# A change to a kernel

A Trainium2 kernel in raw Bass. Each change is traced through the code before it is run; then its result is given, and at the end why.

## The inputs

From the reference program:

~~~python
kernel_name = 'mk_cond_resid_d4_seqx_r4_8e9143'
~~~

The reference program's inputs, by name, type and shape:

~~~text
x: float32 [16, 256, 256]
itok_B_0_7: int32 [16]
condB_zX: float32 [16]
condB_zY: float32 [16]
condB_zR: float32 [16]
fside_BxSxS_0: float32 [16, 256, 256]
itok_B_18_1004: int32 [16]
itok_B_0_2: int32 [16]
L0_cond_weight: float32 [8, 256, 256]
L0_cond_bias: float32 [8, 256]
L2_cond_Wq: float32 [256, 256]
L2_cond_bq: float32 [256]
L2_cond_Wk: float32 [256, 256]
L2_cond_bk: float32 [256]
L2_cond_Wv: float32 [256, 256]
L2_cond_bv: float32 [256]
L2_cond_Wo: float32 [256, 256]
L2_cond_bo: float32 [256]
L2_cond_b_prev: float32 [1, 1, 256]
L2_cond_b_self: float32 [1, 1, 256]
L3_cond_wi: float32 [5, 256, 1024]
L3_cond_wo: float32 [5, 1024, 256]
L3_cond_swi: float32 [2, 256, 1024]
L3_cond_swo: float32 [2, 1024, 256]
L3_cond_g1: float32 [768, 256]
L3_cond_g2: float32 [256, 3]
~~~

## The kernel

This version passes the check below. Parts that the changes do not touch are left out, as marked.

~~~python
from contextlib import ExitStack
import numpy as np
import concourse.bass as bass
from concourse import mybir
ALU = mybir.AluOpType
ACT = mybir.ActivationFunctionType
F32 = mybir.dt.float32
F32R = mybir.dt.float32r
BF16 = mybir.dt.bfloat16
F16 = mybir.dt.float16
I32 = mybir.dt.int32
AX_X = mybir.AxisListType.X
P = 128
B = 16
S = 256
D = 256
C = D // P
H = 16
DH = D // H
SCALE = 1.0 / DH ** 0.5
HALF = H // 2
F = 1024
FC = F // P
NE = 3
CHOSEN = 2
STEPS = 4
LSTEPS = NE * STEPS
VW = 3 * DH + 1
ROWS_MAX = 3 * DH + 1
ROWS_EXP = ROWS_MAX + 2
MASKED = -1.0e30
EARLY = ["xT", "wT", "sT", "x1", "ks", "q", "lap", "vs"]
ATTENTION = (["kp", "vp", "self"] + [f"S{h}" for h in range(H)] + ["mT"] + [f"E{h}" for h in range(H)])
USES = EARLY + ATTENTION
USE = {name: n for n, name in enumerate(USES)}
NU = len(USES)
assert NU % 2 == 0
ACT_FREES = {"ks", "vs"} | {f"E{h}" for h in range(H)}
ACT_ORDER = [x for x in USES if x in ACT_FREES]
DVE_ORDER = [x for x in USES if x not in ACT_FREES]
HI_OF = {name: n + 1 for n, name in enumerate(["xT", "wT", "sT", "q", "kp"])}
NHI = len(HI_OF)
STEP = [("kp", ""), ("vp", "H0"), ("self", "H1 wi_part wo_load P0"), ("S1", "H2"), ("S3", "P1"), ("S5", "H3"),
        ("S7", "P2 wo_part0"), ("S9", "H4"), ("S11", "P3 wo_part1"), ("S13", "H5"), ("S15", "gate0 P4 wo_part2 H6"),
        ("mT", "P5 H7 P6 wo_part3"), ("E1", "H8"), ("E3", "P7"), ("E5", "H9"), ("E7", "gate1 P8"), ("E9", "half H10"),
        ("E11", "P9"), ("E12", "norm"), ("E13", "H11"), ("E15", "P10"),
        ("pvend", "att"), ("wT", "P11"), ("sT", "aT gate2"), ("x1", "react"), ("ks", "wo"), ("lap", "logits"),
        ("vs", "mix out0 out1")]
DVE_LATER = {"H2": "S2", "H3": "S6", "H4": "S10", "H5": "S14", "E9": "half", "gate2": "react", "wo": "mix"}
AFTER = {name: rest.split() for name, rest in STEP}
BODY = [x for stage in ATTENTION + ["pvend"] + EARLY for x in [stage] + AFTER.get(stage, [])]
DVE_BODY = list(BODY)
for name, later in DVE_LATER.items():
    DVE_BODY.remove(name)
    DVE_BODY.insert(DVE_BODY.index(later) + 1, name)
LAG = {x: 0 if x in EARLY + ["react"] else 1 if x in ATTENTION + ["pvend", "half", "norm", "att", "aT", "wo"] else 2 for x in BODY}
SHARED_AT = ["x1", "lap", "self", "S0"]
PARTS = 5
FIRST, LAST = 2, B
def in_turn(i, names=BODY):
    for name in names:
        if not isinstance(i, int) or 0 <= i - LAG[name] < B:
            yield name, i - LAG[name]
NPROB = 3
DVE_PARTS = [h for h in range(H) if h % 2]
N_LO_DVE = [sum(g in DVE_PARTS for g in range(h + 1)) for h in range(H)]
N_LO_POOL = [h + 1 - N_LO_DVE[h] for h in range(H)]
BQ, BK, BO, BV, B_PREV, B_SELF, NVEC = range(7)
LINKS = {"early": 5, "attention": 3 + H // 2, "wo": 2, "rest": 4}
def wait(eng, sem, per_turn, turn, n):
    value = turn * per_turn + n
    if isinstance(value, int) and value <= 0:
        return
    eng.wait_ge(sem, value)
def build(nc, x, side, seq_len, subject, label, z, w0, b0, wqkvo, vecs, wi, wo, swi, swo,
          g1, g2, consts, iota, out):
    with ExitStack() as ctx:
        def sb(name, shape, dt=F32):
            return ctx.enter_context(nc.sbuf_tensor(name, shape, dt))
        def bank(name):
            return ctx.enter_context(nc.psum_tensor(name, [P, 512], F32))
        def sem(name):
            return ctx.enter_context(nc.semaphore(name))
# ... lines 84 to 89 left out
        gate2 = sb("gate2", [P, C, 3])
# ... lines 91 to 93 left out
        vec = sb("vec", [P, C, NVEC])
        ebias = sb("ebias", [P, 3, C])
# ... lines 96 to 108 left out
        att = sb("att", [P, C, D])
# ... lines 110 to 118 left out
        react = sb("react", [P, C, S])
# ... lines 120 to 141 left out
        e_out = sb("e_out", [P, NE, C, S])
        gate_h = sb("gate_h", [P, C, P])
        gate_s = sb("gate_s", [P, 12 + C])
        out_nat = sb("out_nat", [P, C, D])
        mask_dram = nc.dram_tensor("mask_scratch", (B, S), F32R, kind="Internal").ap()
        front_bank = [bank("front0"), bank("front1")]
        pv_bank = [bank("pv0"), bank("pv1")]
        hid_bank = [bank("hid0"), bank("hid1")]
# ... lines 150 to 173 left out
        x3_split = sem("x3_split")
# ... lines 175 to 196 left out
        chosen_hi = sem("chosen_hi")
        hid_filled = sem("hid_filled")
        hid_hi_done = sem("hid_hi_done")
        hid_split = sem("hid_split")
        step_done = sem("step_done")
        e_out_done = sem("e_out_done")
        gate_done = sem("gate_done")
        gate_relu = sem("gate_relu")
        logits_done = sem("logits_done")
        logits_read = sem("logits_read")
        gate_exp = sem("gate_exp")
        gate_set = sem("gate_set")
        scaled = sem("scaled")
        x3_read = sem("x3_read")
        mix_link = sem("mix_link")
        mixed = sem("mixed")
        out_copied = sem("out_copied")
        stored = sem("stored")
        early_link = sem("early_link")
        attention_link = sem("attention_link")
        wo_link = sem("wo_link")
        rest_link = sem("rest_link")
        def front_psum(name):
            return front_bank[USE[name] % 2]
        def chunked(t):
            return t[:, :].rearrange("p (c t) -> p c t", c=C)
        def wait_filled(eng, i, name):
            wait(eng, filled, NU, i, USE[name] + 1)
        def wait_freed_dve(eng, i, name):
            wait(eng, freed_dve, len(DVE_ORDER), i, DVE_ORDER.index(name) + 1)
        def wait_freed_act(eng, i, name):
            wait(eng, freed_act, len(ACT_ORDER), i, ACT_ORDER.index(name) + 1)
        def wait_prob_split(eng, i, h):
            if h in DVE_PARTS:
                wait(eng, prob_split_dve, N_LO_DVE[-1], i, N_LO_DVE[h])
            elif h >= 0:
                wait(eng, prob_split_pool, N_LO_POOL[-1], i, N_LO_POOL[h])
        def expert_w(part, e):
            w_in = part[:, e, 0:C * F].rearrange("p (k f) -> p k f", k=C)
            w_out = part[:, e, C * F:2 * C * F].rearrange("p (f d) -> p f d", d=D)
            return w_in, w_out
        block = ctx.enter_context(nc.Block())
        @block.sync
        def _(sp):
            def load_x(b):
                sp.dma_start(x_nat[:, :, :], x[bass.ds(b, 1)].rearrange("o (n p) d -> p (o n) d", p=P)).then_inc(x_in, 16)
            def load_s(b):
                sp.dma_start(s_nat[:, :, :], side[bass.ds(b, 1)].rearrange("o (n p) d -> p (o n) d", p=P)).then_inc(s_in, 16)
            def chooser(row, b, count):
                return sp.value_load(row[0:1, bass.ds(b, 1)], min_val=0, max_val=count - 1)
            def load_w0(who):
                sp.dma_start(w0_nat[:, :, :], w0[bass.ds(who, 1)].rearrange("o (n p) h -> p (o n) h", p=P)).then_inc(w0_in, 16)
            def load_small(b, who):
                sp.dma_start(b0_sb[:, :], b0[bass.ds(who, 1)].rearrange("o p c -> (o p) c")).then_inc(small_in, 16)
                sp.dma_start(z_sb[:, :], z[bass.ds(b, 1)].to_broadcast([P, 3])).then_inc(small_in, 16)
            def load_wi(kind):
                sp.dma_start(raw[:, :].rearrange("p (k f) -> p k f", k=C),
                             wi[bass.ds(kind, 1)].rearrange("o (k p) f -> p (o k) f", p=P)).then_inc(raw_in, 16)
            def load_wo(kind):
                sp.dma_start(raw[:, :].rearrange("p (f d) -> p f d", d=D),
                             wo[bass.ds(kind, 1)].rearrange("o (f p) d -> p (o f) d", p=P)).then_inc(raw_in, 16)
            def load_shared(n):
                if n % 2 == 0:
                    sp.dma_start(raw[:, :].rearrange("p (k f) -> p k f", k=C),
                                 swi[n // 2].rearrange("(k p) f -> p k f", p=P)).then_inc(raw_in, 16)
                else:
                    sp.dma_start(raw[:, :].rearrange("p (f d) -> p f d", d=D),
                                 swo[n // 2].rearrange("(f p) d -> p f d", p=P)).then_inc(raw_in, 16)
            def place(rows, part, first_row, done):
                for e in range(2):
                    sp.dma_start(rows[64 * e + first_row:64 * e + first_row + DH, :, :].bitcast(F32),
                                 part[64 * e:64 * e + 64, :, :].bitcast(F32)).then_inc(done, 16)
            def stage(name, i):
                first = isinstance(i, int) and i == 0
                if name == "xT":
                    nxt = (i + 1) % B
                    wait_filled(sp, i, "xT")
                    load_x(nxt)
                    sp.dma_start(k_rows[3 * DH:64 + 3 * DH + 1:64, :, :].bitcast(F32),
                                 mask_dram[bass.ds(i, 1), :].bitcast(F32).unsqueeze(1).to_broadcast([2, HALF, S])
                                 ).then_inc(mask_placed, 16)
                elif name == "wT":
                    who = chooser(subject_sb, (i + 1) % B, w0.shape[0])
                    wait_filled(sp, i, "wT")
                    load_w0(who)
                elif name == "sT":
                    wait_filled(sp, i, "sT")
                    load_s((i + 1) % B)
                    if first:
                        sp.wait_ge(w_split, 1)
                        load_shared(1)
                elif name == "q":
                    wait(sp, hi_done, NHI, i, HI_OF["q"])
                    place(q_rows, p_hi, 0, q_placed)
                    place(q_rows, p_hi, 2 * DH, q_placed)
                elif name == "lap":
                    wait_freed_dve(sp, i, "q")
                    place(q_rows, p_lo, DH, q_placed)
                    who = chooser(subject_sb, (i + 1) % B, w0.shape[0])
                    wait(sp, x2_split, 1, i, 1)
                    load_small((i + 1) % B, who)
                    if first:
                        sp.wait_ge(w_split, 2)
                        load_shared(2)
                elif name == "kp":
                    wait(sp, hi_done, NHI, i, HI_OF["kp"])
                    place(k_rows, ak_hi, 0, k_placed)
                    place(k_rows, ak_hi, DH, k_placed)
                    wait_freed_dve(sp, i, "kp")
                    place(k_rows, ak_lo, 2 * DH, k_placed)
                elif name == "vp" and first:
                    sp.wait_ge(w_split, 3)
                    load_shared(3)
                elif name == "mT":
                    wait_freed_dve(sp, i, "mT")
                    for j in range(2):
                        row = ROWS_MAX + j
                        sp.dma_start(q_rows[row:64 + row + 1:64, :, :].bitcast(F32),
                                     max_rows[:, j, :].bitcast(F32)).then_inc(max_placed, 16)
                elif name == "E2":
                    kind = chooser(label_sb, i, wi.shape[0])
                    wait(sp, w_split, PARTS, i, 4)
                    load_wi(kind)
                elif name == "wo_load":
                    kind = chooser(label_sb, i, wo.shape[0])
                    wait(sp, w_split, PARTS, i, 5)
                    load_wo(kind)
                elif name == "out1":
                    wait(sp, out_copied, C, i, 2 * C)
                    sp.dma_start(out[bass.ds(i, 1)].rearrange("o (n p) d -> p (o n) d", p=P), out_nat[:, :, :]).then_inc(stored, 16)
            sp.dma_start(subject_sb[:, :], subject).then_inc(consts_in, 16)
            sp.dma_start(label_sb[:, :], label).then_inc(consts_in, 16)
            sp.dma_start(ident[:, :], consts[:, 0:P]).then_inc(consts_in, 16)
            load_x(0)
            sp.wait_ge(consts_in, 48)
            load_w0(chooser(subject_sb, 0, w0.shape[0]))
            load_s(0)
            load_small(0, chooser(subject_sb, 0, w0.shape[0]))
            for n in range(4):
                sp.dma_start(raw[:, n * C * D:(n + 1) * C * D].rearrange("p (k f) -> p k f", k=C),
                             wqkvo[n].rearrange("(k p) f -> p k f", p=P)).then_inc(lin_in, 16)
            sp.dma_start(vec[:, :, :], vecs).then_inc(consts_in, 16)
            sp.dma_start(e_out[:, 0, :, :].rearrange("p c t -> p (c t)"), consts[:, P:5 * P]).then_inc(consts_in, 16)
            sp.dma_start(head_ones[:, :], consts[:, 5 * P:5 * P + C * H]).then_inc(consts_in, 16)
            sp.dma_start(iota_sb[:, :], iota).then_inc(consts_in, 16)
            sp.dma_start(len_sb[:, :], seq_len).then_inc(consts_in, 16)
            sp.dma_start(gate1[:, :, :], g1.rearrange("(k p) f -> p k f", p=P)).then_inc(consts_in, 16)
            sp.dma_start(gate2[:, :, :], g2.rearrange("(k p) f -> p k f", p=P)).then_inc(consts_in, 16)
            sp.wait_ge(mask_set, 1)
            sp.dma_start(mask_dram.bitcast(F32), mask_rows.bitcast(F32)).then_inc(stored, 16)
            sp.wait_ge(stored, 16)
            sp.wait_ge(lin_split, 1)
            sp.wait_ge(bias_done, 1)
# ... lines 350 to 363 left out
            sp.wait_ge(small_in, 32 * (B + 1))
            sp.wait_ge(stored, 16 * (B + 1))
        @block.tensor
        def _(pe):
            def product(acc, w_hi, w_lo, a_hi, a_lo, first, last):
                nc.tensor.matmul(acc, w_hi, a_hi, start=first, stop=False)
                nc.tensor.matmul(acc, w_hi, a_lo, start=False, stop=False)
                return nc.tensor.matmul(acc, w_lo, a_hi, start=False, stop=last)
            def linear(n):
                return (lin_hi[:, n, :].rearrange("p (k f) -> p k f", k=C),
                        lin_lo[:, n, :].rearrange("p (k f) -> p k f", k=C))
            def feature_major(psum, w, a_hi, a_lo):
                for c in range(C):
                    for k in range(C):
                        last = product(psum[:, c * S:(c + 1) * S], w[0][:, k, c * P:(c + 1) * P],
                                       w[1][:, k, c * P:(c + 1) * P], a_hi[:, k, :], a_lo[:, k, :], k == 0, k == C - 1)
                return last
            def token_major(psum, w, a_hi, a_lo):
                for t in range(C):
                    for k in range(C):
                        last = product(psum[:, t * D:(t + 1) * D], a_hi[:, k, t * P:(t + 1) * P],
                                       a_lo[:, k, t * P:(t + 1) * P], w[0][:, k, :], w[1][:, k, :], k == 0, k == C - 1)
                return last
            def transposed(psum, src):
                for c in range(C):
                    for t in range(C):
                        last = nc.tensor.transpose(psum[:, c * S + t * P:c * S + (t + 1) * P],
                                                   src[:, t, c * P:(c + 1) * P], ident[:, :])
                return last
            def open_bank(i, name):
                u, seq = USE[name] - 2, i
                if u < 0:
                    u, seq = u + NU, i - 1
                (wait_freed_act if USES[u] in ACT_FREES else wait_freed_dve)(pe, seq, USES[u])
                return front_bank[USE[name] % 2]
            def attend(i, h):
                wait_prob_split(pe, i, h)
                if h == 0:
                    wait(pe, v_split, 1, i, 1)
                if h == HALF:
                    wait(pe, pv_freed, 2, i, 1)
                for t in range(C):
                    acc = pv_bank[t][:, (h % HALF) * VW:(h % HALF + 1) * VW]
                    for k in range(C):
                        at = k * S + t * P
                        nc.tensor.matmul(acc, prob_hi[:, h % NPROB, at:at + P], v_cols[:, k, h, :], start=(k == 0), stop=False)
                        last = nc.tensor.matmul(acc, prob_lo[:, h % NPROB, at:at + P], v_cols[:, k, h, :],
                                                start=False, stop=(k == C - 1))
                last.then_inc(pv_done, 1)
            def front(name, i):
                if name == "pvend":
                    attend(i, H - 2)
                    attend(i, H - 1)
                    return
                psum = open_bank(i, name)
                if name == "xT":
                    wait(pe, x_in, 16, i, 16)
                    last = transposed(psum, x_nat)
                elif name == "wT":
                    wait(pe, w0_in, 16, i, 16)
                    last = transposed(psum, w0_nat)
                elif name == "sT":
                    wait(pe, s_in, 16, i, 16)
                    last = transposed(psum, s_nat)
                elif name == "x1":
                    wait_freed_dve(pe, i, "wT")
                    last = feature_major(psum, (p_hi, p_lo), x_hi, x_lo)
                elif name == "ks":
                    wait_freed_dve(pe, i, "sT")
                    last = feature_major(psum, linear(1), s_hi, s_lo)
                elif name == "q":
# ... lines 435 to 458 left out
                elif name[0] == "S":
# ... lines 460 to 465 left out
                    for t in range(C):
                        last = nc.tensor.matmul(psum[:, t * S:(t + 1) * S], q_rows[at:at + ROWS_MAX, slot, t * P:(t + 1) * P],
                                                k_rows[at:at + ROWS_MAX, slot, :], start=True, stop=True)
                elif name == "mT":
                    wait(pe, max_done, 1, i, 1)
                    for t in range(C):
                        last = nc.tensor.transpose(psum[0:H, t * P:(t + 1) * P], s_max[:, t, :], ident[:, :])
                elif name[0] == "E":
                    h = int(name[1:])
                    if h == 0:
                        wait(pe, max_placed, 16 * 2, i, 16 * 2)
                    at, slot = 64 * (h // HALF), h % HALF
                    for k in range(C):
                        last = nc.tensor.matmul(psum[:, k * S:(k + 1) * S], k_rows[at:at + ROWS_EXP, slot, k * P:(k + 1) * P],
                                                q_rows[at:at + ROWS_EXP, slot, :], start=True, stop=True)
                last.then_inc(filled, 1)
                if name[0] == "E" and int(name[1:]) >= 2:
                    attend(i, int(name[1:]) - 2)
            def hidden(s, j):
                e = s // STEPS
                (hi, _), (lo, _) = expert_w(exp_hi, e), expert_w(exp_lo, e)
                if s == 0:
                    wait(pe, x3_split, 1, j, 1)
                    wait(pe, out_copied, C, j, C)
                    pe.wait_ge(w_split, 4)
                if s == CHOSEN * STEPS:
                    wait(pe, w_split, PARTS, j, 5)
                if s >= 2:
                    wait(pe, hid_split, LSTEPS, j, s - 1)
                psum = hid_bank[s % 2]
                for f in range(2):
                    at = (2 * (s % STEPS) + f) * P
                    for k in range(C):
                        last = product(psum[:, f * S:(f + 1) * S], hi[:, k, at:at + P], lo[:, k, at:at + P],
                                       x3_hi[:, k, :], x3_lo[:, k, :], k == 0, k == C - 1)
                last.then_inc(hid_filled, 1)
            def project(s, j):
                e = s // STEPS
                (_, hi), (_, lo) = expert_w(exp_hi, e), expert_w(exp_lo, e)
                wait(pe, hid_split, LSTEPS, j, s + 1)
                if s and s % STEPS == 0:
                    wait(pe, e_out_done, NE, j, e)
                for f in range(2):
                    n = 2 * (s % STEPS) + f
                    if e == CHOSEN and f == 0:
                        wait(pe, w_split, PARTS, j, 6 + s % STEPS)
                    for c in range(C):
# ... lines 513 to 516 left out
            def rest(name, j):
                if name == "aT":
                    wait(pe, att_done, 1, j, 1)
                    transposed(pv_bank[0], att).then_inc(att_turned, 1)
                elif name == "wo":
                    wait(pe, att_split, 1, j, 1)
                    feature_major(pv_bank[1], linear(3), ak_hi, ak_lo).then_inc(wo_done, 1)
                elif name[0] == "H":
                    hidden(int(name[1:]), j)
                elif name[0] == "P":
                    project(int(name[1:]), j)
                elif name[:-1] == "gate":
                    e = int(name[-1])
                    wait(pe, e_out_done, NE, j, e + 1)
                    for c in range(C):
                        for k in range(C):
                            last = nc.tensor.matmul(out_bank[c][:, S + e:S + e + 1], gate1[:, (e + 1) % NE * C + k, c * P:(c + 1) * P],
                                                    e_out[:, e, k, 0:1], start=(k == 0), stop=(k == C - 1))
                    if e == NE - 1:
                        last.then_inc(gate_done, 1)
                elif name == "logits":
                    wait(pe, gate_relu, 1, j, 1)
                    for c in range(C):
                        last = nc.tensor.matmul(out_bank[0][:, 0:3], gate_h[:, c, :], gate2[:, c, :],
                                                start=(c == 0), stop=(c == C - 1))
                    last.then_inc(logits_done, 1)
                elif name in ("out0", "out1"):
                    t = int(name[3])
                    if t == 0:
                        wait(pe, mixed, 1, j, 1)
                    wait(pe, hid_split, LSTEPS, j, LSTEPS - 1 + t)
                    for c in range(C):
                        last = nc.tensor.transpose(hid_bank[t][:, c * P:(c + 1) * P],
                                                   e_out[:, CHOSEN, c, t * P:(t + 1) * P], ident[:, :])
                    last.then_inc(hid_filled, 1)
            pe.wait_ge(lin_in, 64)
            pe.wait_ge(consts_in, 16 * 10)
            for c in range(C):
                for k in range(C):
                    at = k * D + c * P
                    nc.tensor.matmul(pv_bank[0][:, c:c + 1], raw[:, at:at + P], vec[:, k, B_SELF:B_SELF + 1],
                                     start=(k == 0), stop=(k == C - 1))
            for c in range(C):
                for k in range(C):
                    at = C * D + k * D + c * P
                    last = nc.tensor.matmul(pv_bank[0][:, 2 + 2 * c:4 + 2 * c], raw[:, at:at + P],
                                            vec[:, k, B_PREV:B_PREV + 2], start=(k == 0), stop=(k == C - 1))
            last.then_inc(bias_done, 1)
            pe.wait_ge(consts_set, 4)
            pe.wait_ge(lin_split, 1)
            def stage(name, seq):
                if name in USE or name == "pvend":
                    front(name, seq)
                else:
                    rest(name, seq)
            for i in range(FIRST):
                for name, seq in in_turn(i):
                    stage(name, seq)
            with pe.Fori(FIRST, LAST) as i:
                for name, seq in in_turn(i):
# ... lines 577 to 581 left out
        def _(act):
            def round_hi(i, name, dst, bias=None):
                wait_filled(act, i, name)
                psum = chunked(front_psum(name))
                if bias is None:
                    last = nc.scalar.activation(dst[:, :, :], psum, ACT.Copy)
                else:
                    for c in range(C):
                        last = nc.scalar.activation(dst[:, c, :], psum[:, c, :], ACT.Identity, bias=bias[:, c:c + 1])
                last.then_inc(hi_done, 1)
            def front(name, i):
# ... lines 593 to 598 left out
                elif name == "x1":
                    wait_freed_dve(act, i, name)
                    nc.scalar.activation(react[:, :, :], x1T[:, :, :], ACT.Identity, bias=z_mid[:, :], scale=z_neg[:, :]
                                         ).then_inc(react_done, 1)
                elif name == "ks":
                    wait_filled(act, i, name)
                    psum = chunked(front_psum(name))
                    for c in range(C):
# ... lines 607 to 612 left out
                elif name == "vs":
                    wait_filled(act, i, name)
                    nc.scalar.activation(v_self[:, :, :], chunked(front_psum(name)), ACT.Copy).then_inc(freed_act, 1)
                elif name == "vp":
                    wait_filled(act, i, name)
                    psum = chunked(front_psum(name))
                    for t in range(C):
                        last = nc.scalar.activation(v_cols[:, t, :, 0:DH], psum[:, t, :].rearrange("p (h d) -> p h d", d=DH), ACT.Copy)
                    last.then_inc(v_hi, 1)
                elif name == "mT":
                    wait(act, d_self_done, 1, i, 1)
                    nc.scalar.activation(p_self[:, :, :], d_self[:, :, :], ACT.Exp, scale=SCALE).then_inc(p_self_done, 1)
                elif name[0] == "E":
                    h = int(name[1:])
                    wait_filled(act, i, name)
                    if h >= NPROB:
                        wait_prob_split(act, i, h - NPROB)
                    psum = front_psum(name)
                    last = nc.scalar.activation(prob[:, h % NPROB, :], psum[:, :], ACT.Exp, scale=SCALE)
                    if h not in DVE_PARTS:
                        if h >= NPROB:
                            wait(act, pv_done, H, i, h - NPROB + 1)
                        last = nc.scalar.activation(prob_hi[:, h % NPROB, :], psum[:, :], ACT.Exp, scale=SCALE)
                    last.then_inc(freed_act, 1)
            def chosen_hi_part(first, last, loaded, j):
                wait(act, raw_in, 32, j, 16 * (4 + loaded))
                at = first % (C * F)
                nc.scalar.activation(exp_hi[:, CHOSEN, first:last], raw[:, at:at + last - first], ACT.Copy).then_inc(chosen_hi, 1)
            def keep_output(e, j):
                wait(act, step_done, LSTEPS, j, (e + 1) * STEPS)
                for c in range(C):
                    last = nc.scalar.activation(e_out[:, e, c, :], out_bank[c][:, 0:S], ACT.Copy)
                last.then_inc(e_out_done, 1)
            def rest(name, j):
                if name == "aT":
                    wait(act, att_turned, 1, j, 1)
                    wait(act, k_placed, 16 * 6, j, 16 * 6)
                    psum = chunked(pv_bank[0])
                    for c in range(C):
                        last = nc.scalar.activation(ak_hi[:, c, :], psum[:, c, :], ACT.Identity, bias=vec[:, c, BV:BV + 1])
                    last.then_inc(att_hi_done, 1)
                elif name == "wi_part":
                    chosen_hi_part(0, C * F, 1, j)
                elif name[:-1] == "wo_part":
                    n, size = int(name[-1]), C * F // STEPS
                    chosen_hi_part(C * F + n * size, C * F + (n + 1) * size, 2, j)
                elif name[0] == "H":
                    s = int(name[1:])
                    wait(act, hid_filled, LSTEPS + C, j, s + 1)
                    if s >= 2:
                        wait(act, step_done, LSTEPS, j, s - 1)
                    nc.scalar.activation(hid_hi[:, s % 2, :], hid_bank[s % 2][:, :], ACT.Relu).then_inc(hid_hi_done, 1)
                elif name[0] == "P" and int(name[1:]) % STEPS == STEPS - 1:
                    keep_output(int(name[1:]) // STEPS, j)
                elif name == "logits":
                    wait(act, logits_read, 1, j, 1)
                    nc.scalar.activation(gate_s[:, 4:7], gate_s[:, 1:4], ACT.Exp).then_inc(gate_exp, 1)
                elif name == "mix":
                    wait(act, gate_set, 1, j, 1)
                    for e in (CHOSEN, 0, 1):
                        n = 9 + (e + 1) % NE
                        nc.scalar.activation(e_out[:, e, :, :], e_out[:, e, :, :], ACT.Copy, scale=gate_s[:, n:n + 1]).then_inc(scaled, 1)
                elif name in ("out0", "out1"):
                    t = int(name[3])
                    wait(act, hid_filled, LSTEPS + C, j, LSTEPS + t + 1)
                    if t == 0:
                        wait(act, stored, 16, j, 16)
                    nc.scalar.activation(out_nat[:, t, :], hid_bank[t][:, 0:D], ACT.Copy).then_inc(out_copied, 1)
            act.wait_ge(consts_set, 4)
            act.wait_ge(rows_set, 3)
            def stage(name, seq):
                if name in USE:
                    front(name, seq)
                else:
                    rest(name, seq)
            for i in range(FIRST):
                for name, seq in in_turn(i):
                    stage(name, seq)
            with act.Fori(FIRST, LAST) as i:
                for name, seq in in_turn(i):
                    stage(name, seq)
            for i in range(LAST, B + 2):
                for name, seq in in_turn(i):
                    stage(name, seq)
        @block.vector
        def _(dve):
            link_sems = {"early": early_link, "attention": attention_link, "wo": wo_link, "rest": rest_link}
            linked = dict.fromkeys(LINKS, 0)
            def link(ins, stretch, seq):
                linked[stretch] += 1
                ins.then_inc(link_sems[stretch], 1)
                wait(dve, link_sems[stretch], LINKS[stretch], seq, linked[stretch])
            def lo_part(i, name, hi, lo, bias=None):
                wait(dve, hi_done, NHI, i, HI_OF[name])
                psum = chunked(front_psum(name))
                if bias is None:
                    return nc.vector.tensor_tensor(lo[:, :, :], psum, hi[:, :, :].bitcast(F32), ALU.subtract)
                for c in range(C):
                    last = nc.vector.scalar_tensor_tensor(lo[:, c, :], psum[:, c, :], bias[:, c:c + 1],
                                                          hi[:, c, :].bitcast(F32), ALU.add, ALU.subtract)
                return last
            def front(name, i):
                def linkf(ins):
                    link(ins, "early" if name in EARLY + ["react"] else "attention", i)
                def split(src, hi, lo):
                    linkf(nc.vector.tensor_copy(hi[:, :, :], src[:, :, :]))
                    return nc.vector.tensor_tensor(lo[:, :, :], src[:, :, :], hi[:, :, :].bitcast(F32), ALU.subtract)
# ... lines 720 to 745 left out
                elif name == "lap":
                    wait_filled(dve, i, name)
                    nc.vector.scalar_tensor_tensor(react[:, :, :], psum, z_sb[:, 0:1], react[:, :, :],
                                                   ALU.mult, ALU.add).then_inc(freed_dve, 1)
                    wait_freed_dve(dve, i, name)
                    split(react, x_hi, x_lo).then_inc(x2_split, 1)
                elif name == "q":
                    lo_part(i, name, p_hi, p_lo, ebias[:, 0, :]).then_inc(freed_dve, 1)
                elif name == "self":
                    wait_filled(dve, i, name)
                    nc.vector.tensor_copy(s_self[:, :, :], front_psum(name)[:, 0:C * H].rearrange("p (t h) -> p t h", h=H)
                                          ).then_inc(freed_dve, 1)
                elif name == "kp":
                    lo_part(i, name, ak_hi, ak_lo, ebias[:, 2, :]).then_inc(freed_dve, 1)
                elif name == "vp":
                    wait(dve, v_hi, 1, i, 1)
# ... lines 762 to 794 left out
                if name in ("half", "att"):
                    half = 0 if name == "half" else 1
                    wait(dve, pv_done, H, i, HALF * (half + 1))
                    wait(dve, p_self_done, 1, i, 1)
                    heads = slice(HALF * half, HALF * (half + 1))
# ... lines 800 to 806 left out
                if name in ("norm", "att"):
                    half = 0 if name == "norm" else 1
                    heads = slice(HALF * half, HALF * (half + 1))
                    cols = slice(HALF * DH * half, HALF * DH * (half + 1))
                    wait(dve, pv_freed, 2, i, half + 1)
                    wait(dve, own_done, 1, i, 1)
                    nc.vector.tensor_tensor(att[:, :, cols], att[:, :, cols], v_self[:, :, cols], ALU.add)
# ... lines 814 to 820 left out
            def rest(name, j):
                def linke(ins):
                    link(ins, "wo" if name == "wo" else "rest", j)
# ... lines 824 to 830 left out
                elif name == "wo":
                    wait(dve, wo_done, 1, j, 1)
                    wait(dve, x3_read, 1, j, 0)
                    linke(nc.vector.tensor_tensor(x3T[:, :, :], chunked(pv_bank[1]), x2b[:, :, :], ALU.add))
                    linke(nc.vector.tensor_copy(x3_hi[:, :, :], x3T[:, :, :]))
                    nc.vector.tensor_tensor(x3_lo[:, :, :], x3T[:, :, :], x3_hi[:, :, :].bitcast(F32), ALU.subtract).then_inc(x3_split, 1)
                elif name[0] == "H":
                    s = int(name[1:])
                    wait(dve, hid_hi_done, LSTEPS, j, s + 1)
                    nc.vector.scalar_tensor_tensor(hid_lo[:, s % 2, :], hid_bank[s % 2][:, :], 0.0,
                                                   hid_hi[:, s % 2, :].bitcast(F32), ALU.max, ALU.subtract).then_inc(hid_split, 1)
                elif name == "gate2":
                    wait(dve, gate_done, 1, j, 1)
# ... lines 844 to 854 left out
                elif name == "mix":
                    wait(dve, gate_exp, 1, j, 1)
                    linke(nc.vector.tensor_reduce(gate_s[:, 7:8], gate_s[:, 4:7], AX_X, ALU.add))
                    linke(nc.vector.reciprocal(gate_s[:, 8:9], gate_s[:, 7:8]))
                    nc.vector.tensor_scalar(gate_s[:, 9:12], gate_s[:, 4:7], gate_s[:, 8:9], None, ALU.mult).then_inc(gate_set, 1)
            def turn(i):
                linked.update(dict.fromkeys(LINKS, 0))
                for name, seq in in_turn(i, DVE_BODY):
                    if name in USE or name in ("react", "half", "norm", "att"):
                        front(name, seq)
                    else:
                        rest(name, seq)
                assert all(n in (0, LINKS[stretch]) for stretch, n in linked.items()), linked
            dve.wait_ge(lin_in, 64)
            nc.vector.tensor_copy(lin_hi[:, :, :].rearrange("p n f -> p (n f)"), raw[:, :]).then_inc(consts_set, 1)
            dve.wait_ge(consts_set, 1)
            nc.vector.tensor_tensor(lin_lo[:, :, :].rearrange("p n f -> p (n f)"), raw[:, :],
                                    lin_hi[:, :, :].rearrange("p n f -> p (n f)").bitcast(F32), ALU.subtract).then_inc(lin_split, 1)
            dve.wait_ge(consts_in, 16 * 10)
            nc.vector.tensor_copy(lap_mats[:, :], e_out[:, 0, :, :].rearrange("p c t -> p (c t)")).then_inc(consts_set, 1)
            nc.vector.tensor_copy(len_f[:, :], len_sb[:, :]).then_inc(consts_set, 1)
            dve.wait_ge(consts_set, 3)
            nc.vector.tensor_scalar(mask_rows, iota_sb[:, :], len_f[:, :], MASKED, ALU.is_ge, ALU.mult).then_inc(mask_set, 1)
            dve.wait_ge(bias_done, 1)
            nc.vector.tensor_tensor(ebias[:, 0, :], pv_bank[0][:, 0:2], vec[:, :, BQ], ALU.add
                                    ).then_inc(out_copied, C)
            nc.vector.tensor_tensor(ebias[:, 1, :], pv_bank[0][:, 3:6:2], vec[:, :, BK], ALU.add)
            nc.vector.tensor_tensor(ebias[:, 2, :], pv_bank[0][:, 2:6:2], vec[:, :, BK], ALU.add).then_inc(consts_set, 1)
            dve.wait_ge(consts_set, 4)
            for i in range(FIRST):
                turn(i)
            with dve.Fori(FIRST, LAST) as i:
                turn(i)
            for i in range(LAST, B + 2):
                turn(i)
        @block.gpsimd
        def _(pool):
            def split_shared(n):
                pool.wait_ge(raw_in, 16 * (n + 1))
                cols = slice((n % 2) * C * F, (n % 2 + 1) * C * F)
                nc.gpsimd.tensor_copy(exp_hi[:, n // 2, cols], raw[:, :]).then_inc(w_hi_done, 1)
                pool.wait_ge(w_hi_done, n + 1)
                nc.gpsimd.tensor_tensor(exp_lo[:, n // 2, cols], raw[:, :], exp_hi[:, n // 2, cols].bitcast(F32),
                                        ALU.subtract).then_inc(w_split, 1)
            def split_chosen(first, last, n, j):
                wait(pool, chosen_hi, PARTS, j, n)
                at = first % (C * F)
                nc.gpsimd.tensor_tensor(exp_lo[:, CHOSEN, first:last], raw[:, at:at + last - first],
                                        exp_hi[:, CHOSEN, first:last].bitcast(F32), ALU.subtract).then_inc(w_split, 1)
            def stage(name, i):
                first = isinstance(i, int) and i == 0
                if name == "wi_part":
                    split_chosen(0, C * F, 1, i)
                elif name[:-1] == "wo_part":
                    n, size = int(name[-1]), C * F // STEPS
                    split_chosen(C * F + n * size, C * F + (n + 1) * size, 2 + n, i)
                elif name == "xT":
                    wait_freed_dve(pool, i, "xT")
                    nc.gpsimd.tensor_tensor(x1T[:, :, :], x_hi[:, :, :].bitcast(F32), x_lo[:, :, :].bitcast(F32), ALU.add
                                            ).then_inc(x_summed, 1)
                elif name == "x1":
                    wait_freed_dve(pool, i, "x1")
                    nc.gpsimd.tensor_tensor(beside[:, :, 1:S - 1], x1T[:, :, 0:S - 2], x1T[:, :, 2:S], ALU.add)
                    ends = x1T[:, :, 1:S - 1:S - 3]
                    nc.gpsimd.tensor_tensor(beside[:, :, 0:S:S - 1], ends, ends, ALU.add).then_inc(beside_done, 1)
                elif name == "vs":
                    wait_freed_dve(pool, i, "q")
                    nc.gpsimd.tensor_tensor(beside[:, :, :], p_hi[:, :, :].bitcast(F32), p_lo[:, :, :].bitcast(F32), ALU.add
                                            ).then_inc(q_summed, 1)
                    wait_freed_act(pool, i, "ks")
                    wait(pool, q_summed, 1, i, 1)
                    nc.gpsimd.tensor_tensor(ksT[:, :, :], ksT[:, :, :], beside[:, :, :], ALU.mult).then_inc(qk_done, 1)
                elif name == "mix":
                    y = e_out[:, CHOSEN, :, :]
                    wait(pool, scaled, NE, i, 1)
                    nc.gpsimd.tensor_tensor(y, y, x3T[:, :, :], ALU.add).then_inc(x3_read, 1)
                    for n in range(2):
                        wait(pool, scaled, NE, i, 2 + n)
                        wait(pool, x3_read if n == 0 else mix_link, 1, i, 1)
                        nc.gpsimd.tensor_tensor(y, y, e_out[:, n, :, :], ALU.add).then_inc((mix_link, mixed)[n], 1)
                elif name == "vp":
                    wait_freed_dve(pool, i, "vp")
                    for t in range(C):
                        second, third = (v_cols[:, t, :, n * DH:(n + 1) * DH] for n in (1, 2))
                        last = nc.gpsimd.tensor_tensor(third, v_rest[:, t, :].rearrange("p (h d) -> p h d", d=DH), second, ALU.subtract)
                    last.then_inc(v_split, 1)
                elif name == "mT":
                    wait(pool, p_self_done, 1, i, 1)
                    own = v_self[:, :, :].rearrange("p t (h d) -> p (t h) d", d=DH)
                    nc.gpsimd.tensor_tensor(own, own, p_self[:, :, :].rearrange("p t h -> p (t h)").unsqueeze(2).to_broadcast([P, C * H, DH]),
                                            ALU.mult).then_inc(own_done, 1)
                elif name[0] == "E" and int(name[1:]) not in DVE_PARTS:
                    h = int(name[1:])
                    wait_freed_act(pool, i, name)
                    nc.gpsimd.tensor_tensor(prob_lo[:, h % NPROB, :], prob[:, h % NPROB, :], prob_hi[:, h % NPROB, :],
                                            ALU.subtract).then_inc(prob_split_pool, 1)
                if first and name in SHARED_AT:
                    split_shared(SHARED_AT.index(name))
            nc.gpsimd.memset(q_rows[:, :, :].bitcast(F32), 1.0).then_inc(rows_set, 1)
            nc.gpsimd.memset(k_rows[:, :, :].bitcast(F32), 1.0).then_inc(rows_set, 1)
            nc.gpsimd.memset(v_cols[:, :, :, :], 1.0).then_inc(rows_set, 1)
            pool.wait_ge(rows_set, 3)
            for i in range(FIRST):
                for name, seq in in_turn(i):
# ... lines 959 to 965 left out
def kernel(**inputs):
# ... lines 967 to 974 left out
    def by_partition(v):
        return v.reshape(C, P).T
    vecs = np.stack([by_partition(v) for v in (a["L2_cond_bq"][qk_perm], a["L2_cond_bk"][qk_perm], a["L2_cond_bo"], a["L2_cond_bv"][v_perm],
                                               a["L2_cond_b_prev"].reshape(D), a["L2_cond_b_self"].reshape(D))], axis=2)
    lap = np.zeros((D, D), np.float32)
    for m in range(D):
        lap[m, m] = -2.0
# ... lines 982 to 989 left out
    iota = np.tile(np.arange(S, dtype=np.float32), (B, 1))
# ... lines 991 to 1001 left out
    args = [nc.dram_tensor(k, v.shape, mybir.dt.from_np(v.dtype), kind="ExternalInput").ap() for k, v in arrays.items()]
    out = nc.dram_tensor("out", (B, S, D), F32, kind="ExternalOutput").ap()
# ... lines 1004 to 1006 left out
~~~

## The check

Each version is built for the chip and then run in the instruction-level simulator with its race detector on. The run must end, and the outputs must be finite and agree with the reference within bounds. A version can fail by a data race, a semaphore race, a deadlock, NaN or inf, wrong values, a read of memory that it has not written, or a refusal by the build. The simulator fills memory that was never written with NaN and refuses most reads of bytes that still belong to an earlier tile.

## Change 1, to the kernel above

~~~diff
--- before.py
+++ after.py
@@ -40,20 +40,23 @@
 DVE_ORDER = [x for x in USES if x not in ACT_FREES]
 HI_OF = {name: n + 1 for n, name in enumerate(["xT", "wT", "sT", "q", "kp"])}
 NHI = len(HI_OF)
-STEP = [("kp", ""), ("vp", "H0"), ("self", "H1 wi_part wo_load P0"), ("S1", "H2"), ("S3", "P1"), ("S5", "H3"),
+STEP = [("S1", "H2"), ("S3", "P1"), ("S5", "H3"),
         ("S7", "P2 wo_part0"), ("S9", "H4"), ("S11", "P3 wo_part1"), ("S13", "H5"), ("S15", "gate0 P4 wo_part2 H6"),
         ("mT", "P5 H7 P6 wo_part3"), ("E1", "H8"), ("E3", "P7"), ("E5", "H9"), ("E7", "gate1 P8"), ("E9", "half H10"),
         ("E11", "P9"), ("E12", "norm"), ("E13", "H11"), ("E15", "P10"),
-        ("pvend", "att"), ("wT", "P11"), ("sT", "aT gate2"), ("x1", "react"), ("ks", "wo"), ("lap", "logits"),
-        ("vs", "mix out0 out1")]
-DVE_LATER = {"H2": "S2", "H3": "S6", "H4": "S10", "H5": "S14", "E9": "half", "gate2": "react", "wo": "mix"}
+        ("xT", "P11 pvend att"), ("sT", "aT gate2"), ("x1", "react"), ("ks", "logits wo mix"), ("lap", "scale"),
+        ("vp", "H0"), ("self", "H1 wi_part wo_load sum out0 out1 P0")]
+DVE_LATER = {"H2": "S2", "H3": "S6", "H4": "S10", "H5": "S14", "E9": "half", "wo": "lap"}
 AFTER = {name: rest.split() for name, rest in STEP}
-BODY = [x for stage in ATTENTION + ["pvend"] + EARLY for x in [stage] + AFTER.get(stage, [])]
+FRONT = ATTENTION[3:] + EARLY + ATTENTION[:3]
+BODY = [x for stage in FRONT for x in [stage] + AFTER.get(stage, [])]
 DVE_BODY = list(BODY)
 for name, later in DVE_LATER.items():
     DVE_BODY.remove(name)
     DVE_BODY.insert(DVE_BODY.index(later) + 1, name)
-LAG = {x: 0 if x in EARLY + ["react"] else 1 if x in ATTENTION + ["pvend", "half", "norm", "att", "aT", "wo"] else 2 for x in BODY}
+LAGS = (EARLY + ATTENTION[:3] + ["react"],
+        ATTENTION[3:] + ["half", "norm", "pvend", "att", "aT", "wo", "H0", "H1", "P0", "wi_part", "wo_load"])
+LAG = {x: 0 if x in LAGS[0] else 1 if x in LAGS[1] else 2 for x in BODY}
 SHARED_AT = ["x1", "lap", "self", "S0"]
 PARTS = 5
 FIRST, LAST = 2, B
@@ -210,6 +213,7 @@
         x3_read = sem("x3_read")
         mix_link = sem("mix_link")
         mixed = sem("mixed")
+        out_turned = sem("out_turned")
         out_copied = sem("out_copied")
         stored = sem("stored")
         early_link = sem("early_link")
@@ -322,7 +326,7 @@
                     wait(sp, w_split, PARTS, i, 5)
                     load_wo(kind)
                 elif name == "out1":
-                    wait(sp, out_copied, C, i, 2 * C)
+                    wait(sp, out_copied, C, i, C)
                     sp.dma_start(out[bass.ds(i, 1)].rearrange("o (n p) d -> p (o n) d", p=P), out_nat[:, :, :]).then_inc(stored, 16)
             sp.dma_start(subject_sb[:, :], subject).then_inc(consts_in, 16)
             sp.dma_start(label_sb[:, :], label).then_inc(consts_in, 16)
@@ -400,6 +404,7 @@
                 wait_prob_split(pe, i, h)
                 if h == 0:
                     wait(pe, v_split, 1, i, 1)
+                    wait(pe, out_copied, C, i, 0)
                 if h == HALF:
                     wait(pe, pv_freed, 2, i, 1)
                 for t in range(C):
@@ -486,7 +491,6 @@
                 (hi, _), (lo, _) = expert_w(exp_hi, e), expert_w(exp_lo, e)
                 if s == 0:
                     wait(pe, x3_split, 1, j, 1)
-                    wait(pe, out_copied, C, j, C)
                     pe.wait_ge(w_split, 4)
                 if s == CHOSEN * STEPS:
                     wait(pe, w_split, PARTS, j, 5)
@@ -544,11 +548,11 @@
                     t = int(name[3])
                     if t == 0:
                         wait(pe, mixed, 1, j, 1)
-                    wait(pe, hid_split, LSTEPS, j, LSTEPS - 1 + t)
-                    for c in range(C):
-                        last = nc.tensor.transpose(hid_bank[t][:, c * P:(c + 1) * P],
+                        wait(pe, x3_split, 1, j, 2)
+                    for c in range(C):
+                        last = nc.tensor.transpose(pv_bank[t][:, c * P:(c + 1) * P],
                                                    e_out[:, CHOSEN, c, t * P:(t + 1) * P], ident[:, :])
-                    last.then_inc(hid_filled, 1)
+                    last.then_inc(out_turned, 1)
             pe.wait_ge(lin_in, 64)
             pe.wait_ge(consts_in, 16 * 10)
             for c in range(C):
@@ -658,7 +662,7 @@
                     chosen_hi_part(C * F + n * size, C * F + (n + 1) * size, 2, j)
                 elif name[0] == "H":
                     s = int(name[1:])
-                    wait(act, hid_filled, LSTEPS + C, j, s + 1)
+                    wait(act, hid_filled, LSTEPS, j, s + 1)
                     if s >= 2:
                         wait(act, step_done, LSTEPS, j, s - 1)
                     nc.scalar.activation(hid_hi[:, s % 2, :], hid_bank[s % 2][:, :], ACT.Relu).then_inc(hid_hi_done, 1)
@@ -667,17 +671,17 @@
                 elif name == "logits":
                     wait(act, logits_read, 1, j, 1)
                     nc.scalar.activation(gate_s[:, 4:7], gate_s[:, 1:4], ACT.Exp).then_inc(gate_exp, 1)
-                elif name == "mix":
+                elif name == "scale":
                     wait(act, gate_set, 1, j, 1)
                     for e in (CHOSEN, 0, 1):
                         n = 9 + (e + 1) % NE
                         nc.scalar.activation(e_out[:, e, :, :], e_out[:, e, :, :], ACT.Copy, scale=gate_s[:, n:n + 1]).then_inc(scaled, 1)
                 elif name in ("out0", "out1"):
                     t = int(name[3])
-                    wait(act, hid_filled, LSTEPS + C, j, LSTEPS + t + 1)
+                    wait(act, out_turned, C, j, t + 1)
                     if t == 0:
                         wait(act, stored, 16, j, 16)
-                    nc.scalar.activation(out_nat[:, t, :], hid_bank[t][:, 0:D], ACT.Copy).then_inc(out_copied, 1)
+                    nc.scalar.activation(out_nat[:, t, :], pv_bank[t][:, 0:D], ACT.Copy).then_inc(out_copied, 1)
             act.wait_ge(consts_set, 4)
             act.wait_ge(rows_set, 3)
             def stage(name, seq):
@@ -876,8 +880,7 @@
             dve.wait_ge(consts_set, 3)
             nc.vector.tensor_scalar(mask_rows, iota_sb[:, :], len_f[:, :], MASKED, ALU.is_ge, ALU.mult).then_inc(mask_set, 1)
             dve.wait_ge(bias_done, 1)
-            nc.vector.tensor_tensor(ebias[:, 0, :], pv_bank[0][:, 0:2], vec[:, :, BQ], ALU.add
-                                    ).then_inc(out_copied, C)
+            nc.vector.tensor_tensor(ebias[:, 0, :], pv_bank[0][:, 0:2], vec[:, :, BQ], ALU.add)
             nc.vector.tensor_tensor(ebias[:, 1, :], pv_bank[0][:, 3:6:2], vec[:, :, BK], ALU.add)
             nc.vector.tensor_tensor(ebias[:, 2, :], pv_bank[0][:, 2:6:2], vec[:, :, BK], ALU.add).then_inc(consts_set, 1)
             dve.wait_ge(consts_set, 4)
@@ -924,14 +927,17 @@
                     wait_freed_act(pool, i, "ks")
                     wait(pool, q_summed, 1, i, 1)
                     nc.gpsimd.tensor_tensor(ksT[:, :, :], ksT[:, :, :], beside[:, :, :], ALU.mult).then_inc(qk_done, 1)
-                elif name == "mix":
+                elif name == "scale":
                     y = e_out[:, CHOSEN, :, :]
                     wait(pool, scaled, NE, i, 1)
                     nc.gpsimd.tensor_tensor(y, y, x3T[:, :, :], ALU.add).then_inc(x3_read, 1)
-                    for n in range(2):
-                        wait(pool, scaled, NE, i, 2 + n)
-                        wait(pool, x3_read if n == 0 else mix_link, 1, i, 1)
-                        nc.gpsimd.tensor_tensor(y, y, e_out[:, n, :, :], ALU.add).then_inc((mix_link, mixed)[n], 1)
+                elif name == "sum":
+                    y = e_out[:, CHOSEN, :, :]
+                    wait(pool, scaled, NE, i, NE)
+                    wait(pool, x3_read, 1, i, 1)
+                    nc.gpsimd.tensor_tensor(y, y, e_out[:, 0, :, :], ALU.add).then_inc(mix_link, 1)
+                    wait(pool, mix_link, 1, i, 1)
+                    nc.gpsimd.tensor_tensor(y, y, e_out[:, 1, :, :], ALU.add).then_inc(mixed, 1)
                 elif name == "vp":
                     wait_freed_dve(pool, i, "vp")
                     for t in range(C):
~~~

### Trace

1. The diff, hunk by hunk.
   - Hunk 1: rewrites `STEP`, `DVE_LATER`, `BODY` and `LAG`. A turn now starts at `S0` and ends with `kp vp self`. `kp`, `vp`, `self` drop to lag 0; `H0 H1 P0 wi_part wo_load` drop to lag 1; stages `scale` and `sum` are new.
   - Hunk 2: new semaphore `out_turned`.
   - Hunk 3: the SP `out1` wait on `out_copied` goes from base 2C to C.
   - Hunk 4: `attend` at h == 0 gains `wait(pe, out_copied, C, i, 0)`.
   - Hunk 5: `hidden` at s == 0 loses its `out_copied` wait.
   - Hunk 6: `out0`/`out1` transpose into `pv_bank[t]`, wait for `x3_split`, and increment `out_turned`; the `hid_split` wait goes.
   - Hunks 7 and 8: ACT counts `hid_filled` by `LSTEPS`, `mix` becomes `scale`, and the output copy reads `pv_bank`.
   - Hunk 9: the setup `then_inc(out_copied, C)` goes.
   - Hunk 10: Pool's `mix` is split into `scale` and `sum`.

2. Body order. `FRONT` is S0..S15, mT, E0..E15, the EARLY names, then kp, vp, self. `USES` is unchanged, so USE numbers still rise cyclically: after `self` (seq i, index 10) comes `S0` of the same sequence in the next turn (index 11). `open_bank` takes the use two before. For `S0` that is `vp` of the same seq, freed in the previous turn. The front-bank rotation closes.

3. Shared weights. In turn 0, Pool runs `split_shared` at x1, lap and self (n = 0, 1, 2). n = 3 falls at `S0` with seq 0, in turn 1. SP issues `load_shared(3)` at `vp` of seq 0 after `w_split` 3, which Pool gives at `self`. `E2` of seq 0 waits for `w_split` 4, given at `S0`. These close. Load n = 0 is not among the printed loads, so nothing is claimed about it.

4. Chosen weights. `wi_part` now runs at the end of turn i for seq i-1. Could ACT overwrite `exp_hi[:, CHOSEN]` under the matmuls of seq i-2? Those are H8..H11 at E1..E13 earlier in the turn; ACT's H11 waits `hid_filled` to 12(j+1) first, and TensorE matmuls complete in program order. The wi columns close. For the wo columns, P11 comes after xT, and ACT's `keep_output(2)` waits for `step_done` 12(j+1) before the next `wo_part0`. That closes too.

5. k_rows, q_rows, v_cols. `kp` of seq i now follows E15 of seq i-1 on PE, so `filled` for kp implies that E15 read its rows. ACT writes `v_cols` at `vp` after `filled` for vp, which PE gives after `pvend`. In `wo`, PE reads `ak_hi` before `kp`, and ACT rewrites `ak_hi` only after `filled` for kp. All three close.

6. DVE `wo` moves behind `lap`. It waits `x3_read` ≥ j. In turn i, j = i-1, so Pool's `scale` of seq i-2 must have run. That needs ACT's `scale`, which needs `gate_set` from DVE's `mix`. The DVE order is ks, logits, mix, lap, wo, so `mix` is already issued. No cycle here.

7. DVE link counts. `turn` asserts that each stretch's count is 0 or its constant. `vp` is now lag 0 but would count as "attention" if it links. In turn 0 a linked `vp` alone would give 1, against 11, and the assertion would fire while the kernel is built. The rest of the DVE `vp` body is left out (partly left out: front), so this stays open and carries no finding.

8. `hid_filled`. Only `hidden` now increments it, 12 per sequence, and ACT waits `LSTEPS*j + s + 1`. The counts match. The removed `hid_split` wait protected `hid_bank`, which the outputs no longer use. This closes.

9. `out_copied`, values. Increments: ACT at out0 and out1, one each, so C = 2 per sequence. The setup increment of C is gone. SP's `out1` for seq i waits 2i + 2, which is exactly both copies of seqs 0..i. That matches.

10. The new wait in `attend`: `wait(pe, out_copied, C, i, 0)` gives 2i for sequence i. Is it reachable from the place where it stands?
    - `attend(i, 0)` is called by `attend(i, int(name[1:]) - 2)` at `E2`. `E2` has lag 1, so sequence s meets it in turn s+1.
    - `out0` and `out1` are in neither list of `LAGS`, so they have lag 2. Sequence s has its outputs in turn s+2, after `self`, near the end of the turn.
    - Seq 0, turn 1: the value is 0, and `wait` returns without an instruction. Passes.
    - Seq 1, turn 2 (first trip of the Fori, i = 2): the value is 2. It asks for the copies of seq 0, which belong to `out0`/`out1` of seq 0, in turn 2, far after E2.

11. Can those copies happen while PE stands at E2? ACT's copy does `wait(act, out_turned, C, j, t + 1)`. `out_turned` is incremented only by `last.then_inc(out_turned, 1)` in PE's own `rest`, at `out0`/`out1`, behind the blocked `attend` in PE's instruction stream. The Trainium skill says each engine has its own instruction stream and that MATMULs start in program order; only weight loads are pulled ahead. So PE waits on `out_copied` ≥ 2, ACT on `out_turned` ≥ 1, and the transpose that gives it lies behind PE's wait.

12. Could `out_copied` be 2 already? Turns 0 and 1 contain no `out0`: `in_turn` yields it only where 0 ≤ i - 2. The one increment outside ACT's outputs was the setup `then_inc(out_copied, C)` on `ebias`, and hunk 9 removes it. With that C still there, the count at this point would have been 2. The value is therefore 0 against 2, on every schedule.

13. A second count: `wait(pe, x3_split, 1, j, 2)` in `out0`. `x3_split` rises by one per `wo`, which has lag 1. In a middle turn i = 8, j = 6 and the wait is for 8; `wo` of seq 7 gives 8. In the last turn i = 17, j = 15 and the wait is for 17. `wo` of seq 16 does not exist, because `in_turn` requires the sequence below B, so the total is 16. This would hang as well, but much later.

14. Output bank sharing. `aT` in `pv_bank[0]` is read by ACT before `ak_hi` is split and `wo` is issued; `wo` in `pv_bank[1]` is read by DVE before `x3_split`. The wait for i in steady state thus covers both banks before the output transposes. Pool's `sum` waits `scaled` for all three and then `x3_read`; the second add waits `mix_link`. No race is seen here.

15. Weighing. Two counts cannot be met: `out_copied` at E2 of seq 1 in turn 2, and `x3_split` in turn 17. The first is certain from the printed increments and is met first. The possible link assertion of step 7 would come earlier, but rests on unseen lines. No race was found in the first two turns. The forecast is a hang: PE waits at E2 for output copies that only its own later transposes can release.

Verdict before the run: it deadlocks (chance of passing: 3 in 100).

### Result

The version deadlocked.

~~~text
DeadlockException: Deadlock detected!
simulate(): machine quiescent with 22 timeline(s) still parked — deadlock:
  Core 0: ACT waits for PE, PE waits for ACT.
  The program has branches, so an instruction said to be still to come may never run.
  Core 0: ACT is stuck at I-4560 (FusedRegOps, just before kernel.py:635): filled (Sem112) is 75 and must be >= 76. PE I
~~~

## Trying a fix

Steps 10 to 12: ACT's filled 75 against 76 is E3 of sequence 1, E2's 75 being given; PE's half is cut. The bound must be 2(i - 1), for copies through i - 2. Step 13's last turn needs sequence 14's copies instead of a seventeenth x3_split.

~~~diff
--- before.py
+++ after.py
@@ -405,5 +405,5 @@
                 if h == 0:
                     wait(pe, v_split, 1, i, 1)
-                    wait(pe, out_copied, C, i, 0)
+                    wait(pe, out_copied, C, i, -C)
                 if h == HALF:
                     wait(pe, pv_freed, 2, i, 1)
@@ -549,5 +549,8 @@
                     if t == 0:
                         wait(pe, mixed, 1, j, 1)
-                        wait(pe, x3_split, 1, j, 2)
+                        if isinstance(j, int) and j == B - 1:
+                            wait(pe, out_copied, C, j, 0)
+                        else:
+                            wait(pe, x3_split, 1, j, 2)
                     for c in range(C):
                         last = nc.tensor.transpose(pv_bank[t][:, c * P:(c + 1) * P],
~~~

At E2 of sequence i, the copies through i - 2 belong to the turn before, so PE can pass. For sequence 15 no attention comes between two outputs, and 30 copies guard both banks without the unreachable 17. The first Fori trip waits for a computed zero, which should pass. Left-out DVE lines, moved by the new order, may still hide an ordering fault; that risk is moderate. Chance of passing: 77 in 100.

The patched version passed the check.

The run confirms that both unreachable counts are gone and that the wait for a computed zero passes; the patched version was not run on a chip. The patch cures the fault and keeps the new stage order. It keeps a steady-state `x3_split` wait that H0's own wait, earlier on PE, already covers. The last-turn hunk was not tested alone, and its integer `j` rests on left-out PE lines.

## Why change 1 failed

The rule comes from the code: a wait is met only by increments that do not stand behind it. Before the change, the setup `then_inc(out_copied, C)` put the count one sequence ahead, and the wait in `hidden` added the same C: H0 of sequence j, at lag 2, waited for the copies through j - 1, which belong to the turn before. The change took C from both, but put the wait at E2, which has lag 1, where the copies through i - 1 come later in the same turn.

A second rule holds at the end of the pipeline: a wait for the next sequence has nothing to meet it when that sequence does not exist. The Trainium skill, in "Trainium Architecture — The Big Picture", gives each engine its own instruction stream, synchronized only through semaphores, so a chip should hang too (not run).

The trace in hindsight. Steps 10 to 12 decided it, by the real cause. Step 11 is false in one place: "ACT on `out_turned` ≥ 1". ACT was stuck at E3 on `filled`, before its output copies; PE's wait still depends on its own later transposes. Step 13's second fault is real by arithmetic, was not reached in the failing run, and is replaced by another wait for sequence 15 in the patched version. The runs settle step 7: the build's link assertion did not fire. Step 3 left load n = 0 open and step 7 the DVE `vp` body, both on left-out lines; neither carried the forecast.

To carry over. When a pipeline change adds a wait, moves one to a stage with another lag, or drops a setup increment, write down, for the first trip and the last, the wait's value and the highest count that can be reached without passing that wait.
